# A change to a kernel

A Trainium2 kernel in Tile for eight cores. Each change is traced through the code before it is run; then its result is given, and at the end why.

## The inputs

From the reference program:

~~~python
kernel_name = 'mk_seq_postln_d2_jaxref_r8_34c032'
~~~

The reference program's inputs, by name, type and shape, before any split over the cores:

~~~text
L0_attn_hidden_states: bfloat16 [2, 512, 512]
L0_attn_Wq: bfloat16 [4096, 512]
L0_attn_bq: bfloat16 [4096]
L0_attn_Wk: bfloat16 [1024, 512]
L0_attn_bk: bfloat16 [1024]
L0_attn_Wv: bfloat16 [1024, 512]
L0_attn_bv: bfloat16 [1024]
L0_attn_Wo: bfloat16 [512, 4096]
L0_attn_M: bfloat16 [8, 128, 128]
L0_attn_z: bfloat16 [8, 128]
L0_ffn_w_gate: bfloat16 [1376, 512]
L0_ffn_w_up: bfloat16 [1376, 512]
L0_ffn_w_down: bfloat16 [512, 1376]
L1_attn_Wqkv: bfloat16 [512, 384]
L1_attn_bqkv: bfloat16 [384]
L1_attn_Wo: bfloat16 [128, 512]
L1_attn_bo: bfloat16 [512]
L1_ffn_w_gate: bfloat16 [1376, 512]
L1_ffn_w_up: bfloat16 [1376, 512]
L1_ffn_w_down: bfloat16 [512, 1376]
~~~

## The kernel

This version passes the check below.

~~~python
import concourse.bass as bass
from concourse import mybir
from concourse.masks import make_identity
A = mybir.AluOpType
AF = mybir.ActivationFunctionType
BF = mybir.dt.bfloat16
F32 = mybir.dt.float32
ALL = ("core_a", "core_b", "hbm")
TRUNC = 0.5 - 2.0**-16
MAGIC = 1.5 * 2.0**23
def input_shard_spec():
    return {
        "L0_attn_Wq": (ALL, None),
        "L0_attn_bq": (ALL,),
        "L0_attn_Wo": (None, ALL),
        "L0_attn_M": (ALL, None, None),
        "L0_attn_z": (ALL, None),
        "L0_ffn_w_gate": (ALL, None),
        "L0_ffn_w_up": (ALL, None),
        "L0_ffn_w_down": (ALL, None),
        "L1_ffn_w_gate": (ALL, None),
        "L1_ffn_w_up": (ALL, None),
        "L1_ffn_w_down": (ALL, None),
    }
def kernel(tc, ins, outs):
    nc = tc.nc
    V, S, G, T, SP = nc.vector, nc.scalar, nc.gpsimd, nc.tensor, nc.sync
    out = outs[0]
    with tc.sbuf_pool(name="sb", bufs=1) as sb, tc.psum_pool(
        name="tp", bufs=2
    ) as tpp, tc.psum_pool(name="acc", bufs=6) as accp:
        def tile(shape, dt, name):
            return sb.tile(shape, dt, name=name)
        class Gathered:
            def __init__(self, name, dst, dst_ap, src_ap, **kw):
                self.dst = dst
                self.sem = tc.alloc_semaphore(name)
                G.remote_dma_broadcast_einops(dst_ap, src_ap, remote_sem=self.sem, **kw)
            def wait(self, eng, sixteen):
                eng.wait_ge(self.sem, sixteen, synchronizes=[eng.lower_ap(self.dst[:])])
        def acc(name):
            return accp.tile([128, 512], F32, name=name, tag="acc")
        def tp():
            return tpp.tile([128, 1024], BF, name="tpt", tag="tp")
        def vcopy(o, i):
            V.tensor_copy(o, i)
        def scopy(o, i):
            S.activation(o, i, AF.Copy)
        xall = tile([128, 8, 512], BF, "xall")
        wq = tile([128, 512], BF, "wq")
        wo = tile([128, 4, 512], BF, "wo")
        m_sb = tile([128, 128], BF, "m_sb")
        z_sb = tile([128, 1], BF, "z_sb")
        bq_sb = tile([2, 128], BF, "bq_sb")
        wn = {}
        for layer in (0, 1):
            for nm in ("gate", "up"):
                wn[layer, nm] = tile([86, 2, 512], BF, f"w{layer}{nm}")
            wn[layer, "down"] = tile([64, 1376], BF, f"w{layer}down")
        wqkv = tile([128, 4, 384], BF, "wqkv")
        wo1 = tile([128, 512], BF, "wo1")
        bqk = tile([128, 2], BF, "bqk")
        bv = tile([128, 128], BF, "bv")
        bo = tile([128, 512], BF, "bo")
        zeros = tile([128, 512], BF, "zeros")
        ones = tile([2, 512], BF, "ones")
        V.memset(bq_sb[:], 1.0)
        V.memset(zeros[:], 0.0)
        V.memset(ones[:], 1.0)
        xr = ins["L0_attn_hidden_states"][:, :, :].flatten_outer_dims().rearrange("(r p) c -> p r c", p=128)
        SP.dma_start(out=xall[:, 0:2, :], in_=xr[:, 0:2, :])
        SP.dma_start(out=wq[:], in_=ins["L0_attn_Wq"][0:128, :])
        SP.dma_start(out=xall[:, 2:4, :], in_=xr[:, 2:4, :])
        S.dma_start(out=xall[:, 4:6, :], in_=xr[:, 4:6, :])
        SP.dma_start(out=xall[:, 6:8, :], in_=xr[:, 6:8, :])
        SP.dma_start(out=bq_sb[0:1, :], in_=ins["L0_attn_bq"][0:128].unsqueeze(0))
        SP.dma_start(out=z_sb[:], in_=ins["L0_attn_z"][:, :].rearrange("o d -> d o"))
        SP.dma_start(out=m_sb[:], in_=ins["L0_attn_M"][0])
        SP.dma_start(out=wo[:], in_=ins["L0_attn_Wo"][:, :].rearrange("(t p) c -> p t c", p=128))
        def load_ffn(layer):
            for nm in ("gate", "up"):
                SP.dma_start(out=wn[layer, nm][:], in_=ins[f"L{layer}_ffn_w_{nm}"][:, :].rearrange("(a p) c -> p a c", p=86))
            SP.dma_start(out=wn[layer, "down"][:], in_=ins[f"L{layer}_ffn_w_down"][:, :])
        load_ffn(0)
        WO = tile([128, 8, 512], BF, "WO")
        WGU = {}
        WD = {}
        for layer in (0, 1):
            for nm in ("gate", "up"):
                WGU[layer, nm] = tile([128, 4 * 1376 + 32], BF, f"W{layer}{nm}")
            WD[layer] = [tile([128, 8, 6, 64], BF, f"W{layer}downA"), tile([128, 8, 5, 64], BF, f"W{layer}downB")]
        KV = tile([128, 8, 256], BF, "KV")
        RT = tile([128, 8, 128], BF, "RT")
        OUT = tile([128, 8, 512], BF, "OUT")
        wjunk = tile([128, 16], BF, "wjunk")
        WJ = tile([128, 8, 16], BF, "WJ")
        t16 = T.to_reg(16)
        sp16 = SP.to_reg(16)
        G.memset(wjunk[:], 0.0)
        ident = tile([128, 128], BF, "ident")
        make_identity(nc, ident[:])
        mhalf = tile([128, 1], F32, "mhalf")
        minus1 = tile([128, 1], F32, "minus1")
        V.memset(minus1[:], -1.0)
        dum = tile([128, 1], F32, "dum")
        V.memset(mhalf[:], -0.5)
        V.memset(dum[:], 0.0)
        with tc.manual_schedule():
            def table(f):
                S.activation(dum[:], dum[:], f)
            def warm(n):
                p = acc("warm")
                for _ in range(n):
                    T.matmul(p[:], zeros[:, 0:128], zeros[:], start=True, stop=True)
            table(AF.Exp)
            for layer in (0, 1):
                for nm in ("gate", "up"):
                    G.memset(WGU[layer, nm][:, 4 * 1376 :], 0.0)
            gWJ = Gathered("warm", WJ, WJ[:], wjunk[:], repeat="R p f -> S p R f")
            warm(10)
            def transpose4(src, dst, evac):
                p = tp()
                for k in range(4):
                    T.transpose(p[:, k * 128 : (k + 1) * 128], src[:, k * 128 : (k + 1) * 128], ident[:])
                evac(dst, p[:, 0:512])
            def prep_gu(layer, nm, evac):
                src = wn[layer, nm]
                p = tp()
                for k in range(4):
                    for a in range(2):
                        T.transpose(p[:, k * 172 + a * 86 : k * 172 + (a + 1) * 86],
                                    src[:, a, k * 128 : (k + 1) * 128], ident[0:86, 0:86])
                st = tile([128, 688], BF, f"s{layer}{nm}")
                evac(st[:], p[:, 0:688])
                dst = WGU[layer, nm]
                return lambda: Gathered(f"g{layer}{nm}", dst, dst[:, 0 : 4 * 1376].rearrange("p (k r j) -> p k r j", k=4, r=8),
                                        st[:], repeat="R p (k j) -> S p k R j", sizes={"k": 4})
            def prep_d(layer, evac):
                src = wn[layer, "down"]
                p = tp()
                for c in range(11):
                    n = 128 if c < 10 else 96
                    T.transpose(p[0:n, c * 64 : (c + 1) * 64], src[:, c * 128 : c * 128 + n], ident[0:64, 0:64])
                sa = tile([128, 384], BF, f"s{layer}da")
                sb_ = tile([128, 320], BF, f"s{layer}db")
                G.memset(sb_[64:128, 256:320], 0.0)
                evac(sa[:], p[:, 0:384])
                evac(sb_[:, 0:256], p[:, 384:640])
                evac(sb_[0:96, 256:320], p[0:96, 640:704])
                return [lambda i=i, w=w, s=s: Gathered(f"d{layer}{i}", w, w[:].rearrange("p r c j -> p r (c j)"), s[:],
                                                       repeat="R p f -> S p R f")
                        for i, (w, s) in enumerate(zip(WD[layer], (sa, sb_)))]
            wqT = tile([128, 512], BF, "wqT")
            xT = tile([128, 4, 1024], BF, "xT")
            sig = tile([128, 1024], BF, "sig")
            def x_transpose(j, evac):
                p = tp()
                for k in range(4):
                    for a in range(2):
                        T.transpose(p[:, k * 256 + a * 128 : k * 256 + (a + 1) * 128],
                                    xall[:, 2 * j + a, k * 128 : (k + 1) * 128], ident[:])
                evac(xT[:, :, j * 256 : (j + 1) * 256], p[:].rearrange("p (k t) -> p k t", k=4))
            def q_half(half):
                pq = acc("pq")
                T.matmul(pq[:], bq_sb[:], ones[:], start=True, stop=False)
                for k in range(4):
                    T.matmul(pq[:], wqT[:, k * 128 : (k + 1) * 128], xT[:, k, half * 512 : (half + 1) * 512],
                             start=False, stop=(k == 3))
                e = tile([128, 512], F32, f"e{half}")
                S.activation(e[:], pq[:], AF.Exp, bias=minus1[:])
                V.scalar_tensor_tensor(sig[:, half * 512 : (half + 1) * 512], e[:], 1.0, pq[:], A.min, A.max)
            def num_half(half):
                pden = acc("pden")
                pn = acc("pn")
                for c in range(4):
                    T.matmul(pden[:, c : c + 1], sig[:, half * 512 + c * 128 : half * 512 + (c + 1) * 128], z_sb[:],
                             start=True, stop=True)
                for c in range(4):
                    T.matmul(pn[:, c * 128 : (c + 1) * 128], sig[:, half * 512 + c * 128 : half * 512 + (c + 1) * 128],
                             m_sb[:], start=True, stop=True)
                den = tile([128, 4], F32, f"den{half}")
                V.tensor_scalar(den[:], pden[:, 0:4], 1e-6, None, A.add)
                V.reciprocal(den[:], den[:])
                ret = tile([128, 4, 128], BF, f"ret{half}")
                if half == 0:
                    for c in range(4):
                        S.activation(ret[:, c, :], pn[:, c * 128 : (c + 1) * 128], AF.Copy, scale=den[:, c : c + 1])
                else:
                    V.tensor_tensor(ret[:], pn[:].rearrange("p (h e) -> p h e", h=4),
                                    den[:].unsqueeze(2).broadcast_to((128, 4, 128)), A.mult)
                return ret
            retT = tile([128, 1024], BF, "retT")
            x_transpose(0, vcopy)
            transpose4(wq, wqT[:], scopy)
            x_transpose(1, vcopy)
            x_transpose(2, scopy)
            q_half(0)
            x_transpose(3, vcopy)
            q_half(1)
            ret0 = num_half(0)
            ret1 = num_half(1)
            pwo = acc("pwo")
            for t in range(4):
                for g in range(4):
                    T.matmul(pwo[:, t * 128 : (t + 1) * 128], wo[:, t, g * 128 : (g + 1) * 128], ident[:],
                             start=(g == 0), stop=(g == 3))
            woT = tile([128, 512], BF, "woT")
            scopy(woT[:], pwo[:])
            transpose4(ret0[:].rearrange("p h e -> p (h e)"), retT[:, 0:512], vcopy)
            transpose4(ret1[:].rearrange("p h e -> p (h e)"), retT[:, 512:1024], scopy)
            gWO = Gathered("wo", WO, WO[:], woT[:], repeat="R p f -> S p R f")
            gRT = Gathered("a2a", RT, RT[:], retT[:].rearrange("p (s t) -> p s t", s=8), rearrange="R p S t -> S p R t")
            arrivals = {}
            for nm, evac in (("gate", scopy), ("up", vcopy)):
                arrivals[0, nm] = prep_gu(0, nm, evac)()
            arrivals[0, "down"] = [f() for f in prep_d(0, scopy)]
            pid = T.snap(T.partition_id())
            base = T.snap((T.partition_id() // 4) * 4)
            po = acc("po")
            T.matmul(po[:], ident[:], xall[:, bass.ds(pid, 1), :], start=True, stop=False)
            gWO.wait(T, t16)
            gRT.wait(T, t16)
            for h in range(8):
                T.matmul(po[:], RT[:, h, :], WO[:, h, :], start=False, stop=(h == 7))
            warm(7)
            def layer_norm(y, name):
                st = tile([128, 6], F32, name + "st")
                mv = tile([128, 2], F32, name + "mv")
                rs = tile([128, 1], F32, name + "rs")
                xb = tile([128, 512], BF, name + "xb")
                V.bn_stats(st[:], y[:])
                V.bn_aggr(mv[:], st[:])
                V.tensor_scalar(rs[:], mv[:, 1:2], 1e-5, None, A.add)
                G.tensor_tensor(rs[:], rs[:], mhalf[:], A.pow)
                V.tensor_scalar(xb[:], y[:], mv[:, 0:1], rs[:], A.subtract, A.mult)
                return xb, mv, rs
            def residual(y, mv, rs, name):
                xf = tile([128, 512], F32, name)
                V.tensor_scalar(xf[:], y[:], mv[:, 0:1], rs[:], A.subtract, A.mult)
                return xf
            x1b, mv1, rs1 = layer_norm(po, "l0")
            table(AF.Silu)
            for t in (wn[1, "gate"], wn[1, "up"], wn[1, "down"], wqkv, wo1, bqk, bv, bo):
                V.memset(t[0:1, 0:1] if len(t.shape) == 2 else t[0:1, 0, 0:1], 0.0)
            load_ffn(1)
            SP.dma_start(out=wqkv[:], in_=ins["L1_attn_Wqkv"][:, :].rearrange("(t p) c -> p t c", p=128))
            SP.dma_start(out=bqk[:], in_=ins["L1_attn_bqkv"][0:256].rearrange("(a d) -> d a", d=128))
            SP.dma_start(out=bv[:], in_=ins["L1_attn_bqkv"][256:384].partition_broadcast(128))
            SP.dma_start(out=wo1[:], in_=ins["L1_attn_Wo"][:, :])
            SP.dma_start(out=bo[:], in_=ins["L1_attn_bo"][:].partition_broadcast(128))
            GROUPS = ((0, 2), (2, 5), (5, 8), (8, 11))
            def ffn(layer, xb, mid=None):
                xT = tile([128, 512], BF, f"xT{layer}")
                transpose4(xb, xT[:], vcopy)
                if mid is not None:
                    mid()
                inter = tile([128, 11, 128], BF, f"inter{layer}")
                qs = []
                def finish(g):
                    q, s, n, io = qs[g]
                    V.scalar_tensor_tensor(q[:, 0:n], s[:, 0:n], -TRUNC, q[:, 0:n], A.mult, A.add)
                    V.tensor_scalar(q[:, 0:n], q[:, 0:n], MAGIC, MAGIC + 127.0, A.add, A.min)
                    V.tensor_scalar(io, q[:, 0:n], MAGIC - 128.0, MAGIC, A.max, A.subtract)
                for g, (c0, c1) in enumerate(GROUPS):
                    n = 128 * (c1 - c0)
                    ps = {}
                    for nm in ("gate", "up"):
                        w = WGU[layer, nm]
                        p = ps[nm] = acc("p" + nm)
                        if g == 0:
                            arrivals[layer, nm].wait(T, t16)
                        for c in range(c0, c1):
                            for k in range(4):
                                T.matmul(p[:, (c - c0) * 128 : (c - c0 + 1) * 128],
                                         w[:, k * 1376 + c * 128 : k * 1376 + (c + 1) * 128],
                                         xT[:, k * 128 : (k + 1) * 128], start=(k == 0), stop=(k == 3))
                    sg = tile([128, 384], F32, f"sg{g}")
                    S.activation(sg[:, 0:n], ps["gate"][:, 0:n], AF.Silu, scale=1.0 / 128 if layer == 0 else 1.0)
                    io = inter[:, c0:c1, :].rearrange("p c t -> p (c t)")
                    if layer == 1:
                        V.tensor_tensor(io, ps["up"][:, 0:n], sg[:, 0:n], A.mult)
                    else:
                        q = tile([128, 384], F32, f"q{g}")
                        s = tile([128, 384], F32, f"sn{g}")
                        V.tensor_tensor(q[:, 0:n], ps["up"][:, 0:n], sg[:, 0:n], A.mult)
                        S.activation(s[:, 0:n], q[:, 0:n], AF.Sign)
                        qs.append((q, s, n, io))
                        if g:
                            finish(g - 1)
                if layer == 0:
                    finish(len(GROUPS) - 1)
                pd = acc("pd")
                for c in range(11):
                    n = 128 if c < 10 else 96
                    if c in (0, 6):
                        arrivals[layer, "down"][c // 6].wait(T, t16)
                    w = WD[layer][0][0:n, :, c, :] if c < 6 else WD[layer][1][0:n, :, c - 6, :]
                    T.matmul(pd[:], inter[0:n, c, :], w, start=(c == 0), stop=(c == 10))
                return pd
            res = {}
            def mid0():
                res["x1f"] = residual(po, mv1, rs1, "x1f")
            pd = ffn(0, x1b, mid0)
            table(AF.Exp)
            sn = tile([128, 512], F32, "sn")
            dq = tile([128, 512], F32, "dq")
            y1 = tile([128, 512], F32, "y1")
            S.activation(sn[:], pd[:], AF.Sign)
            V.scalar_tensor_tensor(dq[:], sn[:], -TRUNC / 128, pd[:], A.mult, A.add)
            V.tensor_scalar(dq[:], dq[:], 128.0, MAGIC, A.mult, A.add)
            V.tensor_scalar(dq[:], dq[:], MAGIC + 127.0, MAGIC - 128.0, A.min, A.max)
            V.scalar_tensor_tensor(y1[:], dq[:], -MAGIC, res["x1f"][:], A.add, A.add)
            w1 = [prep_gu(1, "gate", scopy), prep_gu(1, "up", scopy), *prep_d(1, scopy)]
            arrivals[1, "gate"] = w1[0]()
            x2b, mv2, rs2 = layer_norm(y1, "l1")
            x2T = tile([128, 512], BF, "x2T")
            transpose4(x2b, x2T[:], vcopy)
            pk = acc("pk")
            for k in range(4):
                T.matmul(pk[:, 0:128], wqkv[:, k, 128:256], x2T[:, k * 128 : (k + 1) * 128], start=(k == 0), stop=(k == 3))
            pv = acc("pv")
            for k in range(4):
                T.matmul(pv[:, 0:128], x2T[:, k * 128 : (k + 1) * 128], wqkv[:, k, 256:384], start=(k == 0), stop=(k == 3))
            pqq = acc("pqq")
            for k in range(4):
                T.matmul(pqq[:, 0:128], wqkv[:, k, 0:128], x2T[:, k * 128 : (k + 1) * 128], start=(k == 0), stop=(k == 3))
            kv = tile([128, 256], BF, "kv")
            qT = tile([128, 128], BF, "qT")
            bqkf = tile([128, 2], F32, "bqkf")
            V.tensor_scalar(kv[:, 0:128], pk[:, 0:128], bqk[:, 1:2], None, A.add)
            V.tensor_tensor(kv[:, 128:256], pv[:, 0:128], bv[:], A.add)
            gKV = Gathered("kv", KV, KV[:], kv[:], repeat="R p f -> S p R f")
            arrivals[1, "up"] = w1[1]()
            arrivals[1, "down"] = [f() for f in w1[2:]]
            V.tensor_scalar(qT[:], pqq[:, 0:128], bqk[:, 0:1], None, A.add)
            x2f = residual(y1, mv2, rs2, "x2f")
            xb2 = tile([128, 512], F32, "xb2")
            V.tensor_tensor(xb2[:], x2f[:], bo[:], A.add)
            gKV.wait(T, t16)
            psc = acc("psc")
            T.matmul(psc[:], qT[:], KV[:, bass.ds(base, 4), 0:128], start=True, stop=True)
            mx = tile([128, 1], F32, "mx")
            isq = 128.0**-0.5
            V.tensor_reduce(mx[:], psc[:], mybir.AxisListType.X, A.max)
            V.tensor_scalar(mx[:], mx[:], -isq, None, A.mult)
            P = tile([128, 512], BF, "P")
            rsum = tile([128, 1], F32, "rsum")
            S.activation(P[:], psc[:], AF.Exp, bias=mx[:], scale=isq, accum_out=rsum[:])
            table(AF.Silu)
            V.reciprocal(rsum[:], rsum[:])
            PT = tile([128, 512], BF, "PT")
            transpose4(P, PT[:], vcopy)
            pav = acc("pav")
            for k in range(4):
                T.matmul(pav[:, 0:128], KV[:, bass.ds(base + k, 1), 128:256], PT[:, k * 128 : (k + 1) * 128],
                         start=(k == 0), stop=(k == 3))
            oT = tile([128, 128], BF, "oT")
            vcopy(oT[:], pav[:, 0:128])
            pao = acc("pao")
            T.matmul(pao[:], oT[:], wo1[:], start=True, stop=True)
            y2 = tile([128, 512], F32, "y2")
            V.scalar_tensor_tensor(y2[:], pao[:], rsum[:], xb2[:], A.mult, A.add)
            warm(7)
            x3b, mv3, rs3 = layer_norm(y2, "l2")
            def mid1():
                res["x3f"] = residual(y2, mv3, rs3, "x3f")
            pd = ffn(1, x3b, mid1)
            y3 = tile([128, 512], F32, "y3")
            V.tensor_tensor(y3[:], pd[:], res["x3f"][:], A.add)
            ob, _, _ = layer_norm(y3, "l3")
            gOUT = Gathered("fin", OUT, OUT[:], ob[:], repeat="R p f -> S p R f")
            gWJ.wait(SP, sp16)
            gOUT.wait(SP, sp16)
            of = out[:, :, :].flatten_outer_dims().rearrange("(r p) f -> p r f", p=128)
            SP.dma_start(out=of, in_=OUT[:])
~~~

## The check

Each version is built for the chip and then run in the instruction-level simulator with its race detector on. The run must end, and the outputs must be finite and agree with the reference within bounds. A version can fail by a data race, a semaphore race, a deadlock, NaN or inf, wrong values, a read of memory that it has not written, or a refusal by the build. The simulator fills memory that was never written with NaN and refuses most reads of bytes that still belong to an earlier tile. Tile gives a tile its slot at its first write; tiles of one tag take their slots in the order in which the code first writes them, while other ready work may be reordered; a deadlock over slots is found when the kernel is built. The race detector takes semaphore waits and drains, with what follows from them, as order. Queue order serves between TensorE's matmuls and transposes, except in the row-tile case below; on another engine it does not order a compute instruction's write after an earlier compute instruction's read, whatever the distance. It also counts as data races, when nothing orders them, two engines on one PSUM bank and 32-partition quadrant, reads included; two matmuls from different row tiles of one tiling mode into one bank and quadrant; and two Pool instructions in which different Q7 cores both read or both write the same 16 partitions, the cores being counted from each operand's start partition. A wait on an engine's compute instruction covers its earlier compute instructions. Most reads of SBUF or PSUM bytes last written under another tensor's name are refused, padding included.

## Change 1, to the kernel above

~~~diff
--- before.py
+++ after.py
@@ -31,11 +31,14 @@
     ) as tpp, tc.psum_pool(name="acc", bufs=6) as accp:
         def tile(shape, dt, name):
             return sb.tile(shape, dt, name=name)
+        sends = []
         class Gathered:
             def __init__(self, name, dst, dst_ap, src_ap, **kw):
                 self.dst = dst
-                self.sem = tc.alloc_semaphore(name)
-                G.remote_dma_broadcast_einops(dst_ap, src_ap, remote_sem=self.sem, **kw)
+                self.sem = tc.alloc_semaphore(name + "_r")
+                self.sent = tc.alloc_semaphore(name + "_l")
+                self.trigger = G.remote_dma_broadcast_einops(dst_ap, src_ap, remote_sem=self.sem, local_sem=self.sent, **kw)
+                sends.append(self)
             def wait(self, eng, sixteen):
                 eng.wait_ge(self.sem, sixteen, synchronizes=[eng.lower_ap(self.dst[:])])
         def acc(name):
@@ -64,19 +67,19 @@
         bo = tile([128, 512], BF, "bo")
         zeros = tile([128, 512], BF, "zeros")
         ones = tile([2, 512], BF, "ones")
-        V.memset(bq_sb[:], 1.0)
         V.memset(zeros[:], 0.0)
-        V.memset(ones[:], 1.0)
+        G.memset(bq_sb[:], 1.0)
+        G.memset(ones[:], 1.0)
         xr = ins["L0_attn_hidden_states"][:, :, :].flatten_outer_dims().rearrange("(r p) c -> p r c", p=128)
         SP.dma_start(out=xall[:, 0:2, :], in_=xr[:, 0:2, :])
+        S.dma_start(out=xall[:, 2:4, :], in_=xr[:, 2:4, :])
         SP.dma_start(out=wq[:], in_=ins["L0_attn_Wq"][0:128, :])
-        SP.dma_start(out=xall[:, 2:4, :], in_=xr[:, 2:4, :])
-        S.dma_start(out=xall[:, 4:6, :], in_=xr[:, 4:6, :])
+        SP.dma_start(out=wo[:], in_=ins["L0_attn_Wo"][:, :].rearrange("(t p) c -> p t c", p=128))
+        SP.dma_start(out=xall[:, 4:6, :], in_=xr[:, 4:6, :])
+        SP.dma_start(out=bq_sb[0:1, :], in_=ins["L0_attn_bq"][0:128].unsqueeze(0))
         SP.dma_start(out=xall[:, 6:8, :], in_=xr[:, 6:8, :])
-        SP.dma_start(out=bq_sb[0:1, :], in_=ins["L0_attn_bq"][0:128].unsqueeze(0))
         SP.dma_start(out=z_sb[:], in_=ins["L0_attn_z"][:, :].rearrange("o d -> d o"))
         SP.dma_start(out=m_sb[:], in_=ins["L0_attn_M"][0])
-        SP.dma_start(out=wo[:], in_=ins["L0_attn_Wo"][:, :].rearrange("(t p) c -> p t c", p=128))
         def load_ffn(layer):
             for nm in ("gate", "up"):
                 SP.dma_start(out=wn[layer, nm][:], in_=ins[f"L{layer}_ffn_w_{nm}"][:, :].rearrange("(a p) c -> p a c", p=86))
@@ -117,7 +120,7 @@
                 for nm in ("gate", "up"):
                     G.memset(WGU[layer, nm][:, 4 * 1376 :], 0.0)
             gWJ = Gathered("warm", WJ, WJ[:], wjunk[:], repeat="R p f -> S p R f")
-            warm(10)
+            warm(8)
             def transpose4(src, dst, evac):
                 p = tp()
                 for k in range(4):
@@ -133,8 +136,9 @@
                 st = tile([128, 688], BF, f"s{layer}{nm}")
                 evac(st[:], p[:, 0:688])
                 dst = WGU[layer, nm]
-                return lambda: Gathered(f"g{layer}{nm}", dst, dst[:, 0 : 4 * 1376].rearrange("p (k r j) -> p k r j", k=4, r=8),
-                                        st[:], repeat="R p (k j) -> S p k R j", sizes={"k": 4})
+                d4 = dst[:, 0 : 4 * 1376].rearrange("p (k r j) -> p k r j", k=4, r=8)
+                return [lambda k=k: Gathered(f"g{layer}{nm}{k}", dst, d4[:, k : k + 2], st[:, k * 172 : (k + 2) * 172],
+                                             repeat="R p (k j) -> S p k R j", sizes={"k": 2}) for k in (0, 2)]
             def prep_d(layer, evac):
                 src = wn[layer, "down"]
                 p = tp()
@@ -154,7 +158,7 @@
             xT = tile([128, 4, 1024], BF, "xT")
             sig = tile([128, 1024], BF, "sig")
             def x_transpose(j, evac):
-                p = tp()
+                p = accp.tile([128, 1024], BF, name="xtp", tag="acc")
                 for k in range(4):
                     for a in range(2):
                         T.transpose(p[:, k * 256 + a * 128 : k * 256 + (a + 1) * 128],
@@ -182,23 +186,14 @@
                 V.tensor_scalar(den[:], pden[:, 0:4], 1e-6, None, A.add)
                 V.reciprocal(den[:], den[:])
                 ret = tile([128, 4, 128], BF, f"ret{half}")
-                if half == 0:
-                    for c in range(4):
-                        S.activation(ret[:, c, :], pn[:, c * 128 : (c + 1) * 128], AF.Copy, scale=den[:, c : c + 1])
-                else:
-                    V.tensor_tensor(ret[:], pn[:].rearrange("p (h e) -> p h e", h=4),
-                                    den[:].unsqueeze(2).broadcast_to((128, 4, 128)), A.mult)
+                V.tensor_tensor(ret[:], pn[:].rearrange("p (h e) -> p h e", h=4),
+                                den[:].unsqueeze(2).broadcast_to((128, 4, 128)), A.mult)
                 return ret
             retT = tile([128, 1024], BF, "retT")
             x_transpose(0, vcopy)
             transpose4(wq, wqT[:], scopy)
             x_transpose(1, vcopy)
-            x_transpose(2, scopy)
             q_half(0)
-            x_transpose(3, vcopy)
-            q_half(1)
-            ret0 = num_half(0)
-            ret1 = num_half(1)
             pwo = acc("pwo")
             for t in range(4):
                 for g in range(4):
@@ -206,13 +201,20 @@
                              start=(g == 0), stop=(g == 3))
             woT = tile([128, 512], BF, "woT")
             scopy(woT[:], pwo[:])
-            transpose4(ret0[:].rearrange("p h e -> p (h e)"), retT[:, 0:512], vcopy)
-            transpose4(ret1[:].rearrange("p h e -> p (h e)"), retT[:, 512:1024], scopy)
             gWO = Gathered("wo", WO, WO[:], woT[:], repeat="R p f -> S p R f")
+            x_transpose(2, scopy)
+            x_transpose(3, vcopy)
+            ret0 = num_half(0)
+            q_half(1)
+            arrivals = {}
+            pending = prep_gu(0, "gate", scopy)
+            arrivals[0, "gate"] = [pending.pop(0)()]
+            transpose4(ret0[:].rearrange("p h e -> p (h e)"), retT[:, 0:512], scopy)
+            ret1 = num_half(1)
+            transpose4(ret1[:].rearrange("p h e -> p (h e)"), retT[:, 512:1024], vcopy)
             gRT = Gathered("a2a", RT, RT[:], retT[:].rearrange("p (s t) -> p s t", s=8), rearrange="R p S t -> S p R t")
-            arrivals = {}
-            for nm, evac in (("gate", scopy), ("up", vcopy)):
-                arrivals[0, nm] = prep_gu(0, nm, evac)()
+            arrivals[0, "gate"] += [pending.pop(0)()]
+            arrivals[0, "up"] = [f() for f in prep_gu(0, "up", vcopy)]
             arrivals[0, "down"] = [f() for f in prep_d(0, scopy)]
             pid = T.snap(T.partition_id())
             base = T.snap((T.partition_id() // 4) * 4)
@@ -230,9 +232,10 @@
                 xb = tile([128, 512], BF, name + "xb")
                 V.bn_stats(st[:], y[:])
                 V.bn_aggr(mv[:], st[:])
-                V.tensor_scalar(rs[:], mv[:, 1:2], 1e-5, None, A.add)
-                G.tensor_tensor(rs[:], rs[:], mhalf[:], A.pow)
-                V.tensor_scalar(xb[:], y[:], mv[:, 0:1], rs[:], A.subtract, A.mult)
+                G.scalar_tensor_tensor(rs[:], mv[:, 1:2], 1e-5, mhalf[:], A.add, A.pow)
+                for h in range(2):
+                    c = slice(h * 256, h * 256 + 256)
+                    V.tensor_scalar(xb[:, c], y[:, c], mv[:, 0:1], rs[:], A.subtract, A.mult)
                 return xb, mv, rs
             def residual(y, mv, rs, name):
                 xf = tile([128, 512], F32, name)
@@ -248,7 +251,7 @@
             SP.dma_start(out=bv[:], in_=ins["L1_attn_bqkv"][256:384].partition_broadcast(128))
             SP.dma_start(out=wo1[:], in_=ins["L1_attn_Wo"][:, :])
             SP.dma_start(out=bo[:], in_=ins["L1_attn_bo"][:].partition_broadcast(128))
-            GROUPS = ((0, 2), (2, 5), (5, 8), (8, 11))
+            GROUPS = ((0, 3), (3, 6), (6, 9), (9, 11))
             def ffn(layer, xb, mid=None):
                 xT = tile([128, 512], BF, f"xT{layer}")
                 transpose4(xb, xT[:], vcopy)
@@ -256,10 +259,14 @@
                     mid()
                 inter = tile([128, 11, 128], BF, f"inter{layer}")
                 qs = []
-                def finish(g):
+                def quant_a(g):
                     q, s, n, io = qs[g]
                     V.scalar_tensor_tensor(q[:, 0:n], s[:, 0:n], -TRUNC, q[:, 0:n], A.mult, A.add)
+                def quant_b(g):
+                    q, s, n, io = qs[g]
                     V.tensor_scalar(q[:, 0:n], q[:, 0:n], MAGIC, MAGIC + 127.0, A.add, A.min)
+                def quant_c(g):
+                    q, s, n, io = qs[g]
                     V.tensor_scalar(io, q[:, 0:n], MAGIC - 128.0, MAGIC, A.max, A.subtract)
                 for g, (c0, c1) in enumerate(GROUPS):
                     n = 128 * (c1 - c0)
@@ -267,10 +274,10 @@
                     for nm in ("gate", "up"):
                         w = WGU[layer, nm]
                         p = ps[nm] = acc("p" + nm)
-                        if g == 0:
-                            arrivals[layer, nm].wait(T, t16)
                         for c in range(c0, c1):
                             for k in range(4):
+                                if c == 0 and k in (0, 2):
+                                    arrivals[layer, nm][k // 2].wait(T, t16)
                                 T.matmul(p[:, (c - c0) * 128 : (c - c0 + 1) * 128],
                                          w[:, k * 1376 + c * 128 : k * 1376 + (c + 1) * 128],
                                          xT[:, k * 128 : (k + 1) * 128], start=(k == 0), stop=(k == 3))
@@ -282,13 +289,21 @@
                     else:
                         q = tile([128, 384], F32, f"q{g}")
                         s = tile([128, 384], F32, f"sn{g}")
+                        if g >= 2:
+                            quant_b(g - 2)
                         V.tensor_tensor(q[:, 0:n], ps["up"][:, 0:n], sg[:, 0:n], A.mult)
                         S.activation(s[:, 0:n], q[:, 0:n], AF.Sign)
                         qs.append((q, s, n, io))
+                        if g >= 2:
+                            quant_c(g - 2)
                         if g:
-                            finish(g - 1)
+                            quant_a(g - 1)
                 if layer == 0:
-                    finish(len(GROUPS) - 1)
+                    quant_b(2)
+                    quant_a(3)
+                    quant_c(2)
+                    quant_b(3)
+                    quant_c(3)
                 pd = acc("pd")
                 for c in range(11):
                     n = 128 if c < 10 else 96
@@ -311,7 +326,7 @@
             V.tensor_scalar(dq[:], dq[:], MAGIC + 127.0, MAGIC - 128.0, A.min, A.max)
             V.scalar_tensor_tensor(y1[:], dq[:], -MAGIC, res["x1f"][:], A.add, A.add)
             w1 = [prep_gu(1, "gate", scopy), prep_gu(1, "up", scopy), *prep_d(1, scopy)]
-            arrivals[1, "gate"] = w1[0]()
+            arrivals[1, "gate"] = [f() for f in w1[0]]
             x2b, mv2, rs2 = layer_norm(y1, "l1")
             x2T = tile([128, 512], BF, "x2T")
             transpose4(x2b, x2T[:], vcopy)
@@ -330,7 +345,7 @@
             V.tensor_scalar(kv[:, 0:128], pk[:, 0:128], bqk[:, 1:2], None, A.add)
             V.tensor_tensor(kv[:, 128:256], pv[:, 0:128], bv[:], A.add)
             gKV = Gathered("kv", KV, KV[:], kv[:], repeat="R p f -> S p R f")
-            arrivals[1, "up"] = w1[1]()
+            arrivals[1, "up"] = [f() for f in w1[1]]
             arrivals[1, "down"] = [f() for f in w1[2:]]
             V.tensor_scalar(qT[:], pqq[:, 0:128], bqk[:, 0:1], None, A.add)
             x2f = residual(y1, mv2, rs2, "x2f")
@@ -370,6 +385,8 @@
             ob, _, _ = layer_norm(y3, "l3")
             gOUT = Gathered("fin", OUT, OUT[:], ob[:], repeat="R p f -> S p R f")
             gWJ.wait(SP, sp16)
+            for g in sends:
+                SP.wait_ge(g.sent, sp16)
             gOUT.wait(SP, sp16)
             of = out[:, :, :].flatten_outer_dims().rearrange("(r p) f -> p r f", p=128)
             SP.dma_start(out=of, in_=OUT[:])
~~~

### Trace

1. The diff, hunk by hunk.
 - `Gathered`: semaphores `_r` and `_l`, `local_sem`, list `sends`.
 - Preamble: memsets of `bq_sb`, `ones` move to G; loads reordered, `xall[:, 2:4]` on S.
 - `warm(10)` becomes `warm(8)`.
 - `prep_gu` returns two lambdas, k = 0 and 2.
 - `x_transpose` takes tag "acc" instead of "tp".
 - `num_half(0)` scales on V.
 - Prologue reordered; gate piece 0 is sent before "a2a".
 - `layer_norm`: one G `scalar_tensor_tensor`; `xb` in halves.
 - `GROUPS` regrouped; `finish` split in three; waits per k half.
 - `arrivals[1, ...]` become lists.
 - SP waits for each `sent` at the end.

2. Preamble. `G.memset(bq_sb[:], 1.0)` writes partitions 0-1 in SBUF, and the DMA overwrites row 0 afterwards; Tile orders that WAW. Row 1 stays 1.0. `ones` is fully written before `q_half` reads it. Both new Pool memsets start at partition 0, so core 0 serves partitions 0-1 there, as in every other Pool operand starting at 0. The four `xall` loads cover rows 0-7 exactly once: 0:2, 2:4, 4:6, 6:8. `wo` is still loaded before `pwo`. These close.

3. Does the "acc" tag still fit in size? `[128, 1024]` BF is 2048 bytes, and `[128, 512]` F32 is 2048 bytes: one bank each. Pools are 2 + 6 = 8 banks. No size change.

4. Can slot reuse in "acc" form a cycle? First writes run: warm(0), xtp0(1), xtp1(2), pq0(3), pwo(4), xtp2(5), xtp3(reuses warm), pden0(xtp0), pn0(xtp1), pq1(pq0), pden1(pwo), pn1(xtp2), po(xtp3). Taking the slots in turn, each reuse needs the last accesses of the tile six earlier. Every waited reader precedes its waiter in code, so no cycle appears. The "tp" order is wq, gate, ret0, ret1, up, down: ret0 needs the wq copy, ret1 needs the gate copy on S, written before. No cycle there either.

5. Does the new order read something too early? `q_half(0)` reads `xT` columns 0:512, written by `x_transpose(0)` and `(1)`. `num_half(0)` reads `sig[:, 0:512]`, written by `q_half(0)`. `q_half(1)` needs columns 512:1024, from transposes 2 and 3, both ahead. `num_half(1)` follows `q_half(1)`. `retT` is written in both halves before "a2a" reads it. The engines crossed here are covered by Tile's own dependencies.

6. PSUM written-bits: transposes now use banks that matmul groups use later. A 2-byte transpose clears the bank's bits and overwrites, by the Trainium skill's page on PSUM. Each later group begins with `start=True`: pq by the bias matmul, `pden` and `pn` by single matmuls, `pwo` by `g == 0` per t, sequentially. No two groups are open in one bank.

7. `V.tensor_tensor(ret[:], pn..., den...)`: one PSUM tensor input, one SBUF input, out `[128, 4, 128]` in SBUF. The broadcast of `den` gives block c the scalar `den[:, c]`, the same product as the removed loop.

8. Split gather: `d4` is `[128, 4, 8, 172]`; piece 0 is `d4[:, 0:2]`, source `st[:, 0:344]`; piece 2 is `d4[:, 2:4]`, source `st[:, 344:688]`. With `sizes={"k": 2}`, j is 172, matching. Columns are 0:2752 and 2752:5504. `k=k` is bound as a default. Names are "g0gate0", "g0gate2", and so on, all distinct.

9. Do the waits cover the reads? At c = 0, k = 0 the wait takes `arrivals[...][0]`; k = 0 reads 0:128, k = 1 reads 1376:1504, both inside piece 0. At k = 2 the wait takes index 1; k = 2 reads 2752:2880. In the last group, c = 10, k = 1 reads 1376 + 1280 = 2656 to 2784, crossing into piece 1 by 32 columns; T passed that wait at c = 0. k = 3 reads 5408:5536, whose last 32 are the memset pad. Layer 1 has lists too: `[f() for f in w1[0]]`, `w1[1]`, and `w1[2:]` still the two down pieces.

10. Regrouping: sizes 384, 384, 384, 256, all within the 512 columns of a bank and within the `[128, 384]` tiles. Chunks 0..10 are each covered once.

11. Quantisation order. g = 0: append. g = 1: a(0). g = 2: b(0), product, sign, c(0), a(1). g = 3: b(1), product, c(1), a(2). Tail: b(2), a(3), c(2), b(3), c(3). Each group gets a, b, c once in that order, and a(g) follows the sign into `s`. Indices: c(0) at g = 2 reads `qs[0]`; b(3) reads `qs[3]`, appended. All of `inter` 0..10 is written before `pd`. The V chain within each q is a same-engine RAW that Tile guards.

12. Layer norm: `G.scalar_tensor_tensor(rs[:], mv[:, 1:2], 1e-5, mhalf[:], A.add, A.pow)` computes (var + 1e-5) ** -0.5. All operands are SBUF, `[128, 1]`, F32; `po` in PSUM is never touched by G. Would the builder refuse this op on G? `G.tensor_tensor` with `A.pow` is in use before; the Trainium skill does not say for the fused form. Nothing printed refuses it. The halves 0:256 and 256:512 fill `xb` whole.

13. Final waits. Does `g.sent` reach 16? A gather from 8 senders meets `wait_ge(self.sem, 16)`, so each sender contributes 2 per destination. A DMA's completion counts in 16, as the Trainium skill states on DMA, and the local semaphore is used by one send only. A single send per semaphore leaves no other increment that could meet the wait. Semaphores: 17 gathers times 2 is 34, below the 256 on the core, of which some are reserved. All sends are issued on G earlier than SP's wait, and none of them depends on SP work after it.

14. Weighing: the riskiest new access is the crossing read at c = 10, k = 1 of `W{layer}gate`, closed by `if c == 0 and k in (0, 2)` waiting for both pieces in group 0. Residual doubt lies in the local semaphore's count and in the fused Pool op. The forecast is a pass.

Verdict before the run: it passes the check (chance of passing: 77 in 100).

### Result

The version was refused by the build.

~~~text
ValueError: I-391: Engine Pool is invalid for TensorScalarPtr instruction. Must be DVE. A scalar_tensor_tensor runs only on the Vector engine (DVE), and the compiler refuses the program. Use nc.vector.scalar_tensor_tensor
~~~

## Trying a fix

The message refuses a `TensorScalarPtr` instruction on engine Pool and says that `scalar_tensor_tensor` runs only on the Vector engine. The change brought in one such call on `G`, in `layer_norm`: `G.scalar_tensor_tensor(rs[:], mv[:, 1:2], 1e-5, mhalf[:], A.add, A.pow)`. It is emitted for each of the four layer norms, l0 to l3. Every other `scalar_tensor_tensor` is on `V`. The operands and arithmetic are not what is refused; the engine is. A repair has to supply `rs` = (variance + 1e-5) ** -0.5 without the fused form on Pool. The passing kernel did so with an addition on `V` and `G.tensor_tensor` with `A.pow`. Only that pair is restored, because a fused power on `V` is used nowhere in the passing kernel. The halved writes of `xb` stay.

~~~diff
--- before.py
+++ after.py
@@ -233,5 +233,6 @@
                 V.bn_stats(st[:], y[:])
                 V.bn_aggr(mv[:], st[:])
-                G.scalar_tensor_tensor(rs[:], mv[:, 1:2], 1e-5, mhalf[:], A.add, A.pow)
+                V.tensor_scalar(rs[:], mv[:, 1:2], 1e-5, None, A.add)
+                G.tensor_tensor(rs[:], rs[:], mhalf[:], A.pow)
                 for h in range(2):
                     c = slice(h * 256, h * 256 + 256)
~~~

Both restored instructions built and ran in the passing kernel, and Tile orders `V` to `G` to `V` through `rs`, so the refusal should go. No tile or semaphore is added by the patch. The refusal may have hidden a later fault: the count reached by each `sent` semaphore, the split gathers or the new order of `acc` tiles. The slot order and the column ranges hold by recount, so the local semaphore is the main doubt. Chance of passing: 82 in 100.

The patched version was refused by the build.

~~~text
AssertionError: I-174: outside tile_critical, a send's local_sem must be None or one of this TileContext's collective semaphores (tc.collective's local_sem=), whose count wait_inc can announce
~~~

### A second try, on top of the first

The run shows that the Pool refusal is gone and that a second fault, which it hid, now shows. Outside `tile_critical`, the message allows a send's `local_sem` to be only `None` or a collective semaphore from `tc.collective`, whose count `wait_inc` can announce. The change gives every `Gathered` send `local_sem=self.sent`, where `self.sent` comes from `tc.alloc_semaphore(name + "_l")`; the first such send is `gWJ`. The closing `SP.wait_ge(g.sent, sp16)` loop depends on those counts. A repair can leave send completion to Tile, as the passing kernel did by naming no `local_sem`. Removing the argument alone would leave SP waiting on semaphores that nothing increments, so the allocation, the list `sends` and the loop go too. The split gathers and their receive waits stay.

~~~diff
--- before.py
+++ after.py
@@ -32,12 +32,9 @@
         def tile(shape, dt, name):
             return sb.tile(shape, dt, name=name)
-        sends = []
         class Gathered:
             def __init__(self, name, dst, dst_ap, src_ap, **kw):
                 self.dst = dst
                 self.sem = tc.alloc_semaphore(name + "_r")
-                self.sent = tc.alloc_semaphore(name + "_l")
-                self.trigger = G.remote_dma_broadcast_einops(dst_ap, src_ap, remote_sem=self.sem, local_sem=self.sent, **kw)
-                sends.append(self)
+                G.remote_dma_broadcast_einops(dst_ap, src_ap, remote_sem=self.sem, **kw)
             def wait(self, eng, sixteen):
                 eng.wait_ge(self.sem, sixteen, synchronizes=[eng.lower_ap(self.dst[:])])
@@ -387,6 +384,4 @@
             gOUT = Gathered("fin", OUT, OUT[:], ob[:], repeat="R p f -> S p R f")
             gWJ.wait(SP, sp16)
-            for g in sends:
-                SP.wait_ge(g.sent, sp16)
             gOUT.wait(SP, sp16)
             of = out[:, :, :].flatten_outer_dims().rearrange("(r p) f -> p r f", p=128)
~~~

The send call is again the form that built and ran in the passing kernel, with a receive semaphore for each gather, and no wait on a local count remains. Every receive semaphore still has its wait for 16, the split pieces included. What remains untested includes the split gather's access pattern with `sizes={"k": 2}`, the reordered prologue and the reuse of `acc` slots by the 2-byte transposes. Each was recounted without a fault, which favours a pass. Chance of passing: 80 in 100.

The patched version passed the check.

The run confirms that, with the fused Pool power and the local semaphores gone, the build accepts the program and the check passes; it was not run on a chip. The patch cures both faults. It gives up the fusion in `layer_norm` and the change's closing waits on SP for its own send counts. The split gathers, regrouping, staged quantisation and new prologue stay. No other printed place needs mending.

## Why change 1 failed

Two rules decide the case, and both come from the build's messages. First, the fused two-operation instruction with a tensor operand belongs to the Vector engine. Operand memory and shape play no part: `rs`, `mv` and `mhalf` are all F32 in SBUF. Before the change the addition ran on `V`, and the power ran on `G` as a plain `tensor_tensor`.

Second, in a send outside a critical section the local semaphore must be left to Tile or come from a collective, so that its count can be announced. A semaphore from `tc.alloc_semaphore` served as `remote_sem` throughout, which says nothing of the local side. Before the change `Gathered` named no local semaphore, and SP waited only for arrivals.

Both refusals turn on what the call names, an instruction on an engine or a semaphore for a send, not on any schedule.

On a chip. The build refuses this version, so no program exists and nothing reaches a chip.

The trace in hindsight. Step 12 went wrong. It reached the deciding line and asked the right question, "Would the builder refuse this op on G?", then closed it with "Nothing printed refuses it". That took a missing rule as permission, and treated `G.tensor_tensor` with `A.pow` as evidence for a different opcode. The unchanged code gave a warning: it issues each `scalar_tensor_tensor` on `V`, and it kept the add and the power as two instructions on two engines.

Step 13 missed the second fault. It counts the 17 gathers rightly, but asks only whether `g.sent` reaches 16, not whether a send may take that semaphore at all. The build refuses it before any count matters. The unchanged `Gathered` passes no semaphore but `remote_sem`, so nothing printed showed the new argument to be legal.

Step 14 did list the fused Pool op and the local semaphore as residual doubt, the latter only for its count, yet ranked the read at c = 10 as the riskiest place. The patched version keeps that read and passes.

To carry over. When a change moves or fuses work onto Pool, check that the exact instruction is allowed on that engine; another opcode with the same ALU operation running there does not show it. Check likewise that a call may take a newly passed semaphore before counting what it receives.
